# A change to a kernel

A Trainium2 kernel in Tile. Each change is traced through the code before it is run; then its result is given, and at the end why.

## The inputs

From the reference program:

~~~python
kernel_name = 'mk_conv_attn_hybrid_d2_conv_nchw256_76ff1d'
~~~

The reference program's inputs, by name, type and shape:

~~~text
x: float32 [2, 256, 56, 56]
L0_conv_w_qkv1: float32 [768, 256]
L0_conv_w_qkv2: float32 [768, 1, 3, 3]
L0_conv_rpb0: float32 [4, 13, 13]
L0_conv_rpb1: float32 [4, 13, 13]
L0_conv_w_proj: float32 [256, 256]
L1_attn_Wq: float32 [256, 256]
L1_attn_Wk: float32 [256, 256]
L1_attn_Wv: float32 [256, 256]
L1_attn_Wm: float32 [256, 256]
L1_attn_W1: float32 [512, 512]
L1_attn_W2: float32 [512, 256]
L1_attn_g1: float32 [256]
L1_attn_b1: float32 [256]
L1_attn_g2: float32 [256]
L1_attn_b2: float32 [256]
L1_ffn_Wr: float32 [256, 8]
L1_ffn_br: float32 [8]
L1_ffn_ln_g: float32 [8, 256]
L1_ffn_ln_b: float32 [8, 256]
L1_ffn_W1: float32 [8, 256, 1024]
L1_ffn_b1: float32 [8, 1024]
L1_ffn_W2: float32 [8, 1024, 256]
L1_ffn_b2: float32 [8, 256]
~~~

## The kernel

This version passes the check below. Parts that the changes do not touch are left out, as marked.

~~~python
from contextlib import ExitStack
from types import SimpleNamespace
import numpy as np
import concourse.bass as bass
import concourse.tile as tile
from concourse import mybir
from concourse.masks import make_identity
from concourse._compat import with_exitstack
F32 = mybir.dt.float32
AF = mybir.ActivationFunctionType
ALU = mybir.AluOpType
AX = mybir.AxisListType
PSUM = bass.MemoryType.PSUM
DRAM = bass.MemoryType.DRAM
P = 128
B, C, HH, WW = 2, 256, 56, 56
T = HH * WW
TT = 112
NT = T // TT
NF = B * T // 128
G = 448
NG = T // G
NA = -(-T // 128)
# ... lines 24 to 34 left out
E = 8
# ... lines 36 to 39 left out
ST = 256
RG = T * B + ST
NTL = (N * K + E * (ST - 1)) // ST
NIF = 3
NDUM = NTL - N * K // ST
NDT = NTL - E
XW = C + 4
def shape_constants():
    p = np.arange(P)
    g8 = ((p[:, None] // 8 == p[None] // 8) / 8.0).astype(np.float32)
    m32 = (p[:, None] // 32 == p[None] // 32).astype(np.float32)
# ... lines 51 to 68 left out
    fill = np.zeros((E + NDUM, ST, XW), np.float32)
    fill[:, :, C] = N + np.arange(ST)
    return {
        "c_g8": g8,
        "c_m32": m32,
# ... lines 74 to 78 left out
        "c_ebase": np.tile(np.arange(E, dtype=np.float32) * RG, (P, 1)),
        "c_dest": (np.arange(NF)[None] * P + p[:, None]).astype(np.float32),
        "c_fill": fill,
        "c_steps": np.tile(ST * np.arange(1, N // ST + 1, dtype=np.float32), (P, 1)),
# ... lines 83 to 91 left out
def hybrid_kernel(ctx: ExitStack, tc: tile.TileContext, a: dict, out: bass.AP):
    nc = tc.nc
    dram = ctx.enter_context(tc.tile_pool(name="dram", bufs=1, space=DRAM))
    const = ctx.enter_context(tc.tile_pool(name="const", bufs=1))
    ident = const.tile([P, P], F32, name="ident")
    make_identity(nc, ident)
# ... lines 98 to 100 left out
    xs = dram.tile([E * RG + NDUM * ST, XW], F32, name="xs")
    y2 = dram.tile([N + ST, C], F32, name="y2")
    rb = dram.tile([NR], F32, name="rb")
    def rstd_of(pool, var, eps, tag):
        n, m = var.shape
# ... lines 106 to 109 left out
    def norm(out_, in_, mv, rstd, i):
        nc.vector.tensor_scalar(
            out_, in_, mv[:, i, 0:1], rstd[:, i : i + 1], ALU.subtract, ALU.mult
        )
    def scatter(dst, index, src, group, **kw):
        ins = nc.gpsimd.indirect_dma_start(
            out=dst[:, :], out_offset=bass.IndirectOffsetOnAxis(ap=index, axis=0),
            in_=src, in_offset=None, **kw,
        )
        tc.declare_no_dep(ins.ins, group=group, reason="rows of their own")
        tc.add_to_no_dep_group(group, ins.ins)
    evac_n = [0]
    def evac(dst, src):
        evac_n[0] += 1
        if evac_n[0] % 2:
            nc.scalar.copy(dst, src)
        else:
            nc.vector.tensor_copy(dst, src)
# ... lines 128 to 134 stand in the diff
            nc.gpsimd.memset(self.cnt, 0.0)
            xa = self.xa.enter_context(tc.tile_pool(name=f"xa{run}", bufs=1, side="right"))
            self.xT = [xa.tile([P, 2, NA * P], F32, name="xT_a"), None]
            self.shared = xa.tile([P, 2, C], F32, name="shared")
            self.kxs = xa.tile([P, 2, C], F32, name="kxs0")
            self.kc = xa.tile([P, 2], F32, name="kc0")
            self.w_k = xa.tile([P, 2, C], F32, name="w_k")
            nc.gpsimd.dma_start(self.w_k, a["L1_attn_Wk"].rearrange("(k p) o -> p k o", p=P))
            self.b2 = xa.tile([P, C], F32, name="b2")
            nc.gpsimd.dma_start(self.b2, a["L1_attn_b2"].partition_broadcast(P))
            self.one = xa.tile([P, 1], F32, name="one")
            nc.vector.memset(self.one, 1.0)
        def at(self, n0, n):
            h = int(n0 >= NA)
            return self.t[h][:, n0 - h * NA : n0 - h * NA + n, :]
        def turned(self, n0, n):
            h = int(n0 >= NA)
            return self.xT[h][:, :, (n0 - h * NA) * P : (n0 - h * NA + n) * P]
        def load(self, n0, n):
            nc.sync.dma_start(
                self.at(n0, n), td[n0 * P : (n0 + n) * P, :].rearrange("(n p) c -> p n c", p=P)
            )
    def elu1(wk, dst, src, tag, bufs):
        m = wk.tile([P, 512], F32, name=f"elu_{tag}", tag="tmp", bufs=bufs)[:, : src.shape[1]]
        nc.scalar.activation(m, src, AF.Relu, scale=-1.0)
        nc.scalar.activation(m, m, AF.Exp, scale=-1.0)
        nc.vector.scalar_tensor_tensor(dst, src, 0.0, m, ALU.max, ALU.add)
    def stats(sm, t):
        n = t.shape[1]
        st = sm.tile([P, 4, 6], F32, name="st")
        mv = sm.tile([P, 4, 2], F32, name="mv")
# ... lines 166 to 168 left out
        return mv, rstd(sm, mv[:, :n, 1], 1.0)
    def rstd(sm, var, scale):
        n = var.shape[1]
        r = sm.tile([P, 4], F32, name="rs")
        with tc.high_priority():
            nc.vector.tensor_scalar(r[:, :n], var, scale, 1e-5, ALU.mult, ALU.add)
            nc.gpsimd.tensor_tensor(r[:, :n], r[:, :n], mhalf[:, :n], ALU.pow)
        return r
    def keys(tk, wk, sm, ps, bufs, kx, acc, n0, n):
        t = tk.at(n0, n)
        mv, rs = stats(sm, t)
        xt = wk.tile([P, 2, C], F32, name="xt")
        pts = ps.tile([P, 2, 2 * P], F32, name="pts", tag="a")
        for k in range(n):
            norm(xt[:, k, :], t[:, k, :], mv, rs, k)
            for ct in range(2):
                nc.tensor.transpose(
                    pts[:, ct, k * P : (k + 1) * P], xt[:, k, ct * P : (ct + 1) * P], ident
                )
        xT = tk.turned(n0, n)
        evac(xT, pts[:, :, : n * P])
        up = sm.tile([P, 2, 2], F32, name="up")
        nc.vector.tensor_scalar(up[:, 0, :n], rs[:, :n], 1.0, None, ALU.add)
        nc.vector.scalar_tensor_tensor(up[:, 1, :n], mv[:, :n, 0], -1.0, rs[:, :n], ALU.mult, ALU.mult)
        for k in range(n):
            nc.gpsimd.tensor_scalar(
                t[:, k, :], t[:, k, :], up[:, 0, k : k + 1], up[:, 1, k : k + 1], ALU.mult, ALU.add
            )
        nc.gpsimd.tensor_tensor(t, t, tk.b2.unsqueeze(1).to_broadcast([P, n, C]), ALU.add)
        yield
        kp = ps.tile([P, 2, C], F32, name="kp", tag="a")
        for k in range(n):
            for ct in range(2):
                nc.tensor.matmul(
                    kp[:, k, :], xT[:, ct, k * P : (k + 1) * P], tk.w_k[:, ct, :],
                    start=(ct == 0), stop=(ct == 1),
                )
        ks = wk.tile([P, 2, C], F32, name="ks")
        elu1(
            wk, ks[:, :n, :].rearrange("p k c -> p (k c)"), kp[:, :n, :].rearrange("p k c -> p (k c)"),
# ... lines 209 to 211 left out
        for k in range(n):
            p = slice(0, P if n == 2 else P // 2)
            for hg in range(2):
                nc.tensor.matmul(
                    kx[:, hg, :], ks[p, k, hg * P : (hg + 1) * P], xt[p, k, :],
                    start=(n0 + k == 0 and hg == 0), stop=(n0 + k in (NA - 1, NF - 1)), skip_group_check=True,
                )
        if n0 == 0:
            nc.gpsimd.tensor_copy(acc, ks)
        elif n == 2:
            nc.gpsimd.tensor_tensor(acc, acc, ks, ALU.add)
        else:
            h = P // 2
            nc.gpsimd.tensor_tensor(acc[:h, 0, :], acc[:h, 0, :], ks[:h, 0, :], ALU.add)
            nc.gpsimd.tensor_copy(tk.shared[h:, 0, :], ks[h:, 0, :])
            nc.gpsimd.tensor_copy(tk.shared[h:, 1, :], xt[h:, 0, :])
        yield
    def close_keys(tk, ps, kx, acc, kxs, kc):
        evac(kxs, kx)
        pk = ps.tile([P, 2], F32, name="pk", tag="a")
        for hg in range(2):
            for k in range(2):
                nc.tensor.matmul(
                    pk[:, hg : hg + 1], acc[:, k, hg * P : (hg + 1) * P], tk.one,
# ... lines 236 to 241 stand in the diff
        for n0 in range(0, NA, 4):
            tk.load(n0, min(4, NA - n0))
        kx = ps.tile([P, 2, C], F32, name="kx")
        acc = wk.tile([P, 2, C], F32, name="kacc", bufs=1)
        for n0 in range(0, NA, 2):
            for _ in keys(tk, wk, sm, ps, 2, kx, acc, n0, min(2, NA - n0)):
                pass
            yield
        close_keys(tk, ps, kx, acc, tk.kxs, tk.kc)
    yd = [dram.tile([3 * C, T], F32, name=f"yd{b}") for b in range(B)]
    xv = a["x"].rearrange("b (ct p) h w -> b p ct (h w)", p=P)
    rows_of = [((3, n + 3), (0, n + 6), (0, n + 3)) for n in KR]
    cols_of = [((3, KC + 3), (0, KC + 6), (0, KC + 3)), ((3, KC + 3), (0, KC + 3))]
    wide = [sum(n for _, n in c) for c in cols_of]
    fp = [[dram.tile([KC, NH, 21, wide[s]], F32, name=f"fp{s}{k}") for k in range(3)] for s in range(2)]
    def project(dst, x_t, parts, wpr):
        for ct in range(2):
            nc.tensor.matmul(
                dst[:, ct * P : (ct + 1) * P], x_t[:, ct, :], ident,
                start=(ct == 0), stop=False, is_transpose=True, skip_group_check=True,
            )
        for k, (o, s) in enumerate(parts):
# ... lines 264 to 269 stand in the diff
        tbp = ph.enter_context(tc.tile_pool(name="p2t", bufs=1))
        ldp = ph.enter_context(tc.tile_pool(name="p2l", bufs=2))
        kp = ph.enter_context(tc.tile_pool(name="p2k", bufs=3))
        vp = ph.enter_context(tc.tile_pool(name="p2v", bufs=2))
        pp = ph.enter_context(tc.tile_pool(name="p2p", bufs=2))
        ac = ph.enter_context(tc.tile_pool(name="p2ac", bufs=2))
        rp_ = ph.enter_context(tc.tile_pool(name="p2r", bufs=1))
        xp = ph.enter_context(tc.tile_pool(name="p2x", bufs=2))
        cw = cv.enter_context(tc.tile_pool(name="p1w", bufs=1, side="right"))
        yp = cv.enter_context(tc.tile_pool(name="p1y", bufs=2, side="right"))
        sp = cv.enter_context(tc.tile_pool(name="p1s", bufs=2, side="right"))
        ps_s = ph.enter_context(tc.tile_pool(name="p2ps", bufs=2, space=PSUM))
        ps_o = ph.enter_context(tc.tile_pool(name="p2po", bufs=1, space=PSUM))
        ps_c = cv.enter_context(tc.tile_pool(name="p1pc", bufs=2, space=PSUM))
# ... lines 284 to 298 left out
        nc.scalar.dma_start(
            w2, a["L0_conv_w_qkv2"].rearrange("(oc p) one kh kw -> p oc (one kh kw)", p=P)
# ... lines 301 to 308 left out
        def bias_tables():
            for s in range(2):
# ... lines 311 to 328 left out
                if s == 0:
                    stage = [ac.tile([P, 2, 800], F32, name="acc1") for _ in range(2)]
# ... lines 331 to 356 left out
        def convolutions(b):
            st = sp.tile([P, 2, NG, 6], F32, name="st")
            mv = sp.tile([P, 2, 2], F32, name="mv")
# ... lines 360 to 381 left out
            for oc in range(6):
# ... lines 383 to 387 left out
                for hf in range(2):
# ... lines 389 to 392 left out
                        py = ps_c.tile([P, 8, WW], F32, name="py", tag="pc")
# ... lines 394 to 411 left out
                    for tap in range(9):
                        dy, dx = divmod(tap, 3)
                        src = ypad[:, 8 + dy : dy + HH // 2, dx : dx + WW]
# ... lines 415 to 477 left out
        held = {}
# ... lines 479 to 495 left out
        def attend(b):
# ... lines 497 to 501 left out
            def prepare(g):
# ... lines 503 to 508 left out
                for what in range(2):
                    pm = ps_s.tile([P, 2, 512], F32, name="s_ps")
                    for s in range(2):
                        for j in range(4):
                            c0 = what * C + s * P
# ... lines 514 to 552 left out
            def band0(r):
# ... lines 554 to 562 left out
                for hf in range(2):
# ... lines 564 to 566 left out
                    pv = po[:, :, : ni * 31].rearrange("p k (i j) -> p k i j", j=31)
# ... lines 568 to 597 left out
            def band1(r):
# ... lines 599 to 601 left out
                for pi in range(2):
                    for pj in range(2):
# ... lines 604 to 610 left out
                        pv = po[:, :, : (i1 - i0) * 28].rearrange("p k (i j) -> p k i j", j=28)
# ... lines 612 to 622 left out
                        for j, a0, a1 in ((r, i0, e[r + 1]), (r + 1, e[r + 1], i1)):
                            acc = strip1(j)[:, :, :, pi, :].rearrange("p k r (c pj) -> p k r c pj", pj=2)
                            accumulate(
                                acc[:, :, a0 - e[j] : a1 - e[j], :, pj], pv[:, :, a0 - i0 : a1 - i0, :]
                            )
                for j in (r, r + 1) if r == 3 else (r,):
                    n = e[j + 1] - e[j]
                    acc = strips1.pop(j)
                    normalise(acc, acc[:, 0, : n * TT], n * TT)
                    o0f = o0.rearrange("p r c -> p (r c)")
                    for k0 in range(0, n, 2):
# ... lines 634 to 639 left out
                        for k in range(kn):
                            project(
                                pj_[:TT, k, :C], x_s[:, :, k * TT : (k + 1) * TT],
                                [
                                    (o0f[:, (i + k) * TT : (i + k + 1) * TT], 0),
                                    (acc[:, 0, (k0 + k) * TT : (k0 + k + 1) * TT], 1),
# ... lines 646 to 649 left out
                        evac(t_i[:, :kn, :], pj_[:TT, :kn, :C])
# ... lines 651 to 654 left out
                        anchors["tokens"] = st.ins
# ... lines 656 to 661 left out
        at = 0
        def advance(n):
            nonlocal at
            while n > 0 and at < B and need[at] <= done[at]:
                need[at] = next(atts[at], None)
                if need[at] is None:
                    at += 1
                n -= 1
        for b in range(B):
            if b > 0:
                load_x(b)
            for k, blocks_done in enumerate(convolutions(b)):
                if b == 0 and k == 0:
                    with tc.issue_after(anchors["pow"]):
                        bias_tables()
                done[b] = blocks_done
# ... lines 678 to 694 stand in the diff
        with ExitStack() as ph:
            wp = ph.enter_context(tc.tile_pool(name="chk2", bufs=1))
            ps = ph.enter_context(tc.tile_pool(name="chkp", bufs=1, space=PSUM))
            n = NR // P
            r = wp.tile([P, n], F32, name="chk_r")
            nc.sync.dma_start(r, rb.rearrange("(p n) -> p n", p=P))
            ok = wp.tile([P, n], F32, name="chk_ok")
            nc.vector.tensor_scalar(ok, r, 1.0 / DEN_MAX, None, ALU.is_ge)
            nc.vector.tensor_scalar(r, r, 1.0 / DEN_MIN, None, ALU.is_le)
            nc.vector.tensor_tensor(ok, ok, r, ALU.mult)
            okc = wp.tile([P, 1], F32, name="chk_c")
            nc.vector.tensor_reduce(okc, ok, AX.X, ALU.add)
            ones = wp.tile([P, 1], F32, name="chk_o")
            nc.vector.memset(ones, 1.0)
            pc = ps.tile([1, 1], F32, name="chk_p")
# ... lines 710 to 713 left out
    def attention_general(ph):
# ... lines 715 to 720 left out
        sm = ph.enter_context(tc.tile_pool(name="p2s", bufs=4))
        ps_s = ph.enter_context(tc.tile_pool(name="p2ps", bufs=2, space=PSUM))
        ps_p = ph.enter_context(tc.tile_pool(name="p2pp", bufs=2, space=PSUM))
        ps_o = ph.enter_context(tc.tile_pool(name="p2po", bufs=1, space=PSUM))
        ps_m = ph.enter_context(tc.tile_pool(name="p2pm", bufs=1, space=PSUM))
# ... lines 726 to 728 left out
        for s, (rows, n, nm, shift) in enumerate(((2, 56, 12, 1), (4, 28, 10, 3))):
# ... lines 730 to 735 left out
            nc.vector.tensor_copy(
                pad[:, :, 0:13], row.unsqueeze(1).to_broadcast([NH * 13, n, 13])
# ... lines 738 to 742 left out
            rm = bp.tile([TT, rows + 6], F32, name=f"rm{s}")
            nc.sync.dma_start(rm, a[f"c_rm{s}"])
            tb = bp.tile([TT, NH, nm, n], F32, name=f"bt{s}")
            for r in range(rows):
                for h in range(NH):
                    src = bass.AP(
# ... lines 749 to 752 left out
                    nc.sync.dma_start(tb[r * n : (r + 1) * n, h, :, :], src)
            flat = tb.rearrange("p h m c -> p (h m) c")
            nc.vector.tensor_tensor(
                flat, flat, cm.unsqueeze(1).to_broadcast([TT, NH * nm, n]), ALU.add
# ... lines 757 to 767 left out
        def attend(qT, kT, k0, nk, bias, chunks):
            po = ps_o.tile([P, TT], F32, name="po")
            for pr in range(2):
# ... lines 771 to 793 left out
                for j in range(2):
                    h = 2 * pr + j
                    hs = slice(HD * h, HD * (h + 1))
                    pt = ps_p.tile([TT, 4, TT], F32, name="pt")
# ... lines 798 to 813 left out
        for b in range(B):
# ... lines 815 to 821 left out
            for pi in range(2):
                for pj in range(2):
# ... lines 824 to 834 left out
                    pm = ps_m.tile([P, G], F32, name="pm")
# ... lines 836 to 838 left out
                    pm = ps_m.tile([P, G], F32, name="pm")
# ... lines 840 to 846 left out
                    for j0, j1 in ((0, 4), (4, 7)):
                        pm = ps_m.tile([P, G], F32, name="pm")
# ... lines 849 to 884 left out
            for g in range(NG + 1):
                pm = ps_m.tile([P, G], F32, name="pm")
                k_ld = ldp.tile([TT, 8, P], F32, name="k_ld")
                if g < NG:
                    n = min(4, 27 - 4 * g)
                    nc.sync.dma_start(k_ld[:, :n, :], odd[:, 4 * g : 4 * g + n, C : C + P])
                    for j in range(n):
                        nc.tensor.transpose(pm[:, j * TT : (j + 1) * TT], k_ld[:, j, :], ident[:TT, :TT])
                    c0 = WW + g * G
                    evac(kT[:, c0 : c0 + n * TT], pm[:, : n * TT])
                else:
                    for j, r in enumerate((0, HH - 1)):
                        nc.sync.dma_start(k_ld[:WW, j, :], ytok[r * WW : (r + 1) * WW, C : C + P])
                        nc.tensor.transpose(pm[:, j * WW : (j + 1) * WW], k_ld[:WW, j, :], ident[:WW, :WW])
                        evac(kT[:, r * WW : (r + 1) * WW], pm[:, j * WW : (j + 1) * WW])
            qall = ytok.rearrange("(j p) f -> p j f", p=TT)
            qT = None
            for i in range(NT):
                if i % 4 == 0:
                    q_ld = ldp.tile([TT, 7, P], F32, name="q_ld")
                    nc.sync.dma_start(q_ld[:, 0:4, :], qall[:, i : i + 4, 0:P])
                    pm = ps_m.tile([P, G], F32, name="pm")
                    for j in range(4):
                        nc.tensor.transpose(pm[:, j * TT : (j + 1) * TT], q_ld[:, j, :], ident[:TT, :TT])
                    qT = qp.tile([P, 7, TT], F32, name="qT0", tag="qT")
                    nc.scalar.mul(qT[:, 0:4, :].rearrange("p j t -> p (j t)"), pm, SCALE)
# ... lines 911 to 928 left out
                pj_ = ps_m.tile([TT, C], F32, name="pj", tag="pm")
# ... lines 930 to 933 left out
    def layer1(ctx, tk):
        run, cnt = tk.run, tk.cnt
        rtp = ctx.enter_context(tc.tile_pool(name=f"rtb{run}", bufs=1))
        tk.t[1] = rtp.tile([P, NF - NA, C], F32, name="t_b")
        groups = [(4 * i, 4) for i in range(6)] + [(24, 1)] + [(25 + 4 * i, 4) for i in range(6)]
        order = groups[:6] + groups[7:12] + [(24, 1), (45, 2), (47, 2)]
        for n0, n in groups[7:]:
            tk.load(n0, n)
        with ExitStack() as ph:
            wp = ph.enter_context(tc.tile_pool(name="p3w", bufs=1))
            wk = ph.enter_context(tc.tile_pool(name="p3k", bufs=2))
            sm = ph.enter_context(tc.tile_pool(name="p3s", bufs=3))
            ps_k = ph.enter_context(tc.tile_pool(name="p3pk", bufs=1, space=PSUM))
            ps_a = ph.enter_context(tc.tile_pool(name="p3pa", bufs=2, space=PSUM))
            ps_q = ph.enter_context(tc.tile_pool(name="p3pq", bufs=2, space=PSUM))
            ps_h = ph.enter_context(tc.tile_pool(name="p3ph", bufs=3, space=PSUM))
            def load(name, src, shape):
                w = wp.tile(shape, F32, name=name)
                nc.gpsimd.dma_start(w, src)
# ... lines 953 to 965 stand in the diff
            dest = load("dest", a["c_dest"], [P, NF])
            ones = wp.tile([P, P], F32, name="ones")
            nc.gpsimd.memset(ones, 1.0)
            g1b1 = wp.tile([P, 2, 2], F32, name="g1b1")
            with nc.allow_non_contiguous_dma(reason="512 values"):
                for k, name in enumerate(("L1_attn_g1", "L1_attn_b1")):
                    nc.gpsimd.dma_start(
                        g1b1[:, :, k : k + 1], a[name].rearrange("(ct p one) -> p ct one", p=P, one=1)
# ... lines 974 to 997 stand in the diff
                nc.scalar.activation(sq, src, AF.Square, accum_out=ss)
            def turn(pts, k, src):
                for ct in range(2):
                    nc.tensor.transpose(pts[ct][:, k * P : (k + 1) * P], src[:, ct * P : (ct + 1) * P], ident)
            def bc(x, n):
                return x.unsqueeze(2).to_broadcast([x.shape[0], x.shape[1], n])
            def parts(n0, n):
# ... lines 1005 to 1043 stand in the diff
                qz = wk.tile([P, 2, 512], F32, name="qz")
                for hg in range(2):
# ... lines 1046 to 1052 stand in the diff
                yield
                for hg in range(2):
# ... lines 1055 to 1061 stand in the diff
                    nc.vector.tensor_tensor(qz[:, hg, :w], qz[:, hg, :w], z[:, :w], ALU.mult)
                out.append(qz)
                yield
            def over(z, d, eps):
                w = d.shape[1]
                dt = wk.tile([P, 512], F32, name="dt", tag="tmp", bufs=4)
                nc.vector.transpose(dt[:, :w], d)
                r = sm.tile([P, 16], F32, name="rz")[:, : w // 32]
                nc.vector.tensor_scalar(
                    r, dt[:, :w].rearrange("p (n k) -> p n k", k=32)[:, :, 0], eps, None, ALU.add
                )
                nc.vector.reciprocal(r, r)
                nc.vector.transpose(z.rearrange("p (n k) -> p n k", k=32), bc(r, 32))
            def message(n0, n, qz, out):
                mns = []
                ss = sm.tile([P, 4], F32, name="ssm")
                for k0 in range(0, n, 2):
                    pm = ps_h.tile([P, 2, C], F32, name="pm", tag="h")
                    for k in range(min(2, n - k0)):
                        for b, c0, c1 in parts(n0, n):
                            p, at = (slice(c0, c1), 0) if n == 1 else (slice(0, P), (k0 + k) * P)
# ... lines 1083 to 1089 stand in the diff
                        rms(pm[:, k, :], ss[:, k0 + k : k0 + k + 1])
                    rs = rstd(sm, ss[:, k0 : k0 + kn], 1.0 / C)
                    mn = wk.tile([P, 2, C], F32, name="mn", bufs=3)
                    for k in range(kn):
                        nc.scalar.mul(mn[:, k, :], pm[:, k, :], rs[:, k : k + 1])
                        mns.append(mn[:, k, :])
                yield
                pts = [ps_q.tile([P, 512], F32, name="mts", tag="q") for _ in range(2)]
                for k in range(n):
                    turn(pts, k, mns[k])
                m2T = wk.tile([P, 2, 512], F32, name="m2T")
                for ct in range(2):
                    evac(m2T[:, ct, : n * P], pts[ct][:, : n * P])
                out.append(m2T)
                yield
            def feed_forward(n0, n, m2T):
                w = n * P
                xT = tk.turned(n0, n)
                hT = wk.tile([P, 4, 512], F32, name="hTl")
                for oc in range(4):
                    p1 = ps_h.tile([P, 512], F32, name="p1", tag="h")
                    for k in range(4):
                        rhs = xT[:, k, :] if k < 2 else m2T[:, k - 2, :w]
                        nc.tensor.matmul(
                            p1[:, :w], fw1[:, k, oc * P : (oc + 1) * P], rhs, start=(k == 0), stop=(k == 3)
                        )
                    nc.scalar.activation(hT[:, oc, :w], p1[:, :w], AF.Relu, bias=hb[:, oc : oc + 1])
                    yield
                ss = sm.tile([P, 4], F32, name="ssf")
                for k0 in range(0, n, 2):
                    kn = min(2, n - k0)
                    py = ps_h.tile([P, 2, C], F32, name="py", tag="h")
                    for k in range(kn):
                        c0 = (k0 + k) * P
                        for kk in range(4):
                            nc.tensor.matmul(
                                py[:, k, :], hT[:, kk, c0 : c0 + P], fw2[:, kk, :],
# ... lines 1127 to 1130 left out
                    rs = rstd(sm, ss[:, k0 : k0 + kn], 1.0 / C)
                    u = wk.tile([P, 2, C], F32, name="u")
                    for k in range(kn):
                        nc.vector.scalar_tensor_tensor(
                            u[:, k, :], py[:, k, :], rs[:, k : k + 1], g2, ALU.mult, ALU.mult
                        )
                    tt = tk.at(n0 + k0, kn)
# ... lines 1138 to 1142 left out
            def top_two(lg, scale, row, n):
                mx = sm.tile([P, 4], F32, name="mx")[:, :n]
                p = sm.tile([P, 4, E], F32, name="prob")[:, :n]
                iob = iota.unsqueeze(1).to_broadcast([P, n, E])
                nc.vector.tensor_tensor(p, lg, bc(scale, E), ALU.mult)
                nc.vector.tensor_tensor(p, p, brb.unsqueeze(1).to_broadcast([P, n, E]), ALU.add)
                nc.vector.tensor_reduce(mx, p, AX.X, ALU.max)
                nc.vector.tensor_tensor(p, p, bc(mx, E), ALU.subtract)
# ... lines 1151 to 1170 left out
                nc.vector.tensor_tensor(row[:, :n, C + 1], ms[1], r, ALU.mult)
                nc.vector.tensor_tensor(ms[0], ms[0], ms[1], ALU.subtract)
                nc.vector.tensor_tensor(row[:, :n, C + 2], ms[0], r, ALU.mult)
                return ohs
            spare = []
            def route(n0, n):
                t = tk.at(n0, n)
                with tc.high_priority():
                    mv, rs = stats(sm, t)
                    rs = rs[:, :n]
                    u = sm.tile([P, 4], F32, name="u4")[:, :n]
                    nc.vector.tensor_tensor(u, mv[:, :n, 1], rs, ALU.mult)
                    nc.vector.tensor_tensor(u, u, rs, ALU.mult)
                    nc.vector.tensor_scalar(u, u, 1e-5, None, ALU.add)
                    rs2 = sm.tile([P, 4], F32, name="rs2")[:, :n]
                    nc.gpsimd.tensor_tensor(rs2, u, mhalf[:, :n], ALU.pow)
                sd2 = sm.tile([P, 4], F32, name="sd2")[:, :n]
                nc.vector.tensor_tensor(sd2, u, rs2, ALU.mult)
                nc.vector.tensor_tensor(rs, rs, rs2, ALU.mult)
                row = spare.pop() if spare else wk.tile([P, 4, XW], F32, name="row")
# ... lines 1191 to 1193 left out
                pts = [ps_a.tile([P, 512], F32, name="pts", tag="a") for _ in range(2)]
# ... lines 1195 to 1198 left out
                x2T = tk.turned(n0, n)
                for ct in range(2):
                    evac(x2T[:, ct, :], pts[ct][:, : n * P])
                yield
                pl = ps_a.tile([P, 4, E], F32, name="pl", tag="a")
# ... lines 1204 to 1210 left out
                m = sm.tile([P, 4, E], F32, name="chosen")
                nc.vector.tensor_tensor(m[:, :n], ohs[0], ohs[1], ALU.add)
                before = sm.tile([P, 4, E], F32, name="before")
# ... lines 1214 to 1218 left out
                pp = ps_a.tile([P, 4, E], F32, name="pp", tag="a")
                nc.tensor.matmul(pp[:, :n], tri, m[:, :n], start=True, stop=False)
                nc.tensor.matmul(pp[:, :n], ones, before[:, :n], start=False, stop=True)
                slot = sm.tile([P, 4, E], F32, name="slot")[:, :n]
                nc.vector.tensor_tensor(slot, pp[:, :n], ebase.unsqueeze(1).to_broadcast([P, n, E]), ALU.add)
                si = sm.tile([P, K, 4], mybir.dt.int32, name="si")
                for k in range(K):
                    sf = sm.tile([P, 4], F32, name=f"sf{k}")[:, :n]
                    nc.vector.tensor_tensor(ohs[k], ohs[k], slot, ALU.mult)
                    nc.vector.tensor_reduce(sf, ohs[k], AX.X, ALU.add)
                    nc.vector.tensor_copy(si[:, k, :n], sf)
                for k in range(n):
# ... lines 1231 to 1237 stand in the diff
            half = slice(P // 2, P)
            nc.gpsimd.tensor_copy(acc[half, 0, :], tk.shared[half, 0, :])
            for hg in range(2):
                nc.tensor.matmul(
                    kx[:, hg, :], tk.shared[half, 0, hg * P : (hg + 1) * P], tk.shared[half, 1, :],
                    start=(hg == 0), stop=False, skip_group_check=True,
# ... lines 1244 to 1249 stand in the diff
                    on = {"p": on.get("r", iter(()))}
                    if s < ng:
                        on["q"] = queries(*order[s], qzs)
                    if 1 <= s < ng + 1:
                        on["m"] = message(*order[s - 1], qzs.pop(0), m2Ts)
                    if 2 <= s < ng + 2:
# ... lines 1256 to 1271 stand in the diff
            w1p = ph.enter_context(tc.tile_pool(name="p4w1", bufs=3, reuse_waits="tile"))
            w2p = ph.enter_context(tc.tile_pool(name="p4w2", bufs=3, reuse_waits="tile"))
            xp = ph.enter_context(tc.tile_pool(name="p4x", bufs=3))
            hp = ph.enter_context(tc.tile_pool(name="p4h", bufs=2))
            ps_h = ph.enter_context(tc.tile_pool(name="p4ph", bufs=4, space=PSUM))
            ps_y = ph.enter_context(tc.tile_pool(name="p4py", bufs=2, space=PSUM))
            ps_t = ph.enter_context(tc.tile_pool(name="p4pt", bufs=2, space=PSUM))
            def load(name, src, shape):
                w = wp.tile(shape, F32, name=name)
                nc.scalar.dma_start(w, src)
                return w
            sel = wp.tile([P, 4 + NJ, E], F32, name="sel")
# ... lines 1284 to 1286 left out
            ebase = load("ebase4", a["c_ebase"], [P, E])
            steps = load("steps", a["c_steps"], [P, N // ST])
            cum = load("cum", a["c_cum"], [P, E, E])
            tnum = load("tnum", a["c_tile"], [P, NDT])
            enum = load("enum", a["c_e"], [P, E])
# ... lines 1292 to 1297 left out
            def make_tables():
                ones = wp.tile([P, P], F32, name="ones4")
                nc.vector.memset(ones, 1.0)
                pc = ps_t.tile([P, E], F32, name="pc", tag="pt")
                nc.tensor.matmul(pc, ones, cnt, start=True, stop=True)
                ce = wp.tile([P, E], F32, name="ce")
                nc.vector.tensor_copy(ce, pc)
                endf = wp.tile([P, E], F32, name="endf")
                nc.vector.tensor_scalar(endf, ce, float(ST), None, ALU.max)
                nc.vector.tensor_tensor(endf, endf, ebase, ALU.add)
                endi = wp.tile([P, E], mybir.dt.int32, name="endi")
                nc.vector.tensor_copy(endi, endf)
                ns = N // ST
                gt = wp.tile([P, E, ns], F32, name="gt")
                nc.vector.tensor_tensor(
                    gt, ce.unsqueeze(2).to_broadcast([P, E, ns]),
                    steps.unsqueeze(1).to_broadcast([P, E, ns]), ALU.is_gt,
                )
                nt = wp.tile([P, E], F32, name="nt")
                nc.vector.tensor_reduce(nt, gt, AX.X, ALU.add)
                nc.vector.tensor_tensor(cum, cum, nt.unsqueeze(1).to_broadcast([P, E, E]), ALU.mult)
                incl = wp.tile([P, E], F32, name="incl")
                nc.vector.tensor_reduce(incl, cum, AX.X, ALU.add)
                last = wp.tile([P, 1], mybir.dt.int32, name="last")
                nc.vector.tensor_copy(last, incl[:, E - 1 : E])
                ge = wp.tile([P, NDT, E], F32, name="ge")
                nc.vector.tensor_tensor(
                    ge, tnum.unsqueeze(2).to_broadcast([P, NDT, E]),
                    incl.unsqueeze(1).to_broadcast([P, NDT, E]), ALU.is_ge,
                )
                et = wp.tile([P, NDT], F32, name="et")
                nc.vector.tensor_reduce(et, ge, AX.X, ALU.add)
                nc.vector.tensor_scalar(et, et, float(E - 1), None, ALU.min)
                etm = wp.tile([P, NDT], F32, name="etm")
# ... lines 1332 to 1338 left out
                rt = wp.tile([P, NDT], F32, name=f"rt{run}")
# ... lines 1340 to 1357 left out
            def fetch(t):
# ... lines 1359 to 1364 left out
                rows = xs[t * RG : t * RG + ST, :] if t < E else xs[bass.ds(r, ST), :]
# ... lines 1366 to 1382 left out
            def expert_tile(t):
# ... lines 1384 to 1411 left out
                for j in range(NJ):
                    p1 = ps_h.tile([P, ST], F32, name="ph")
# ... lines 1414 to 1427 left out
                nc.vector.tensor_tensor(yt, py, b2e.unsqueeze(1).to_broadcast([P, 2, C]), ALU.add)
                for h in range(2):
                    nc.gpsimd.tensor_scalar(
                        yt[:, h, :], yt[:, h, :], eq[:, h : h + 1], 1.0, ALU.mult, ALU.mult
                    )
                    scatter(y2, idi[:, h : h + 1], yt[:, h, :], f"y2{run}.{t}", compute_op=ALU.add)
# ... lines 1434 to 1445 left out
            for n0, n in groups:
# ... lines 1447 to 1450 left out
                for ct in range(2):
                    pt = ps_t.tile([P, 512], F32, name="pto", tag="pt")
                    for k in range(n):
                        nc.tensor.transpose(
                            pt[:, k * P : (k + 1) * P], yr[:, k, ct * P : (ct + 1) * P], ident
                        )
                    o_sb = xp.tile([P, 512], F32, name="o_sb")
                    evac(o_sb[:, : n * P], pt[:, : n * P])
                    for b in range(B):
                        c0, c1 = max(n0 * P, b * T), min((n0 + n) * P, (b + 1) * T)
                        if c0 < c1:
                            nc.scalar.dma_start(
                                ov[b, ct, :, c0 - b * T : c1 - b * T], o_sb[:, c0 - n0 * P : c1 - n0 * P]
                            )
        tk.rt.close()
    with ExitStack() as ph:
        tokens = front(ph)
    bad = check_sums()
    with ExitStack() as ph:
        layer1(ph, tokens)
    bad = nc.values_load(
        bad[0:1, 0:1], min_val=0, max_val=1, skip_runtime_bounds_check_because="a comparison's result"
    )
# ... lines 1474 to 1485 stand in the diff
    "L1_attn_Wq", "L1_attn_Wk", "L1_attn_Wv", "L1_attn_Wm", "L1_attn_W1", "L1_attn_W2",
    "L1_attn_g1", "L1_attn_b1", "L1_attn_g2", "L1_attn_b2",
    "L1_ffn_Wr", "L1_ffn_br", "L1_ffn_W1", "L1_ffn_W2", "L1_ffn_b2",
]
_TURNED = {
    "w_qkv1_t": "L0_conv_w_qkv1",
    "w_proj_t": "L0_conv_w_proj",
    "ln_g_t": "L1_ffn_ln_g",
    "ln_b_t": "L1_ffn_ln_b",
    "b1_t": "L1_ffn_b1",
}
def kernel(**inputs):
# ... lines 1498 to 1504 left out
    aps = {
        n[3:]: nc.dram_tensor(n, v.shape, mybir.dt.from_np(v.dtype), kind="ExternalInput").ap()
# ... lines 1507 to 1513 left out
~~~

## The check

Each version is built for the chip and then run in the instruction-level simulator with its race detector on. The run must end, and the outputs must be finite and agree with the reference within bounds. A version can fail by a data race, a semaphore race, a deadlock, NaN or inf, wrong values, a read of memory that it has not written, or a refusal by the build. The simulator fills memory that was never written with NaN and refuses most reads of bytes that still belong to an earlier tile. Tile gives a tile its slot at its first write; tiles of one tag take their slots in the order in which the code first writes them, while other ready work may be reordered; a deadlock over slots is found when the kernel is built. The race detector takes semaphore waits and drains, with what follows from them, as order. Queue order serves between TensorE's matmuls and transposes, except in the row-tile case below; on another engine it does not order a compute instruction's write after an earlier compute instruction's read, whatever the distance. It also counts as data races, when nothing orders them, two engines on one PSUM bank and 32-partition quadrant, reads included; two matmuls from different row tiles of one tiling mode into one bank and quadrant; and two Pool instructions in which different Q7 cores both read or both write the same 16 partitions, the cores being counted from each operand's start partition. A wait on an engine's compute instruction covers its earlier compute instructions. Most reads of SBUF or PSUM bytes last written under another tensor's name are refused, padding included.

## Change 1, to the kernel above

~~~diff
--- before.py
+++ after.py
@@ -128,7 +128,7 @@
     class Tokens:
         def __init__(self, run):
             self.run = run
-            self.rt, self.xa, self.kw = ExitStack(), ExitStack(), ExitStack()
+            self.rt, self.xa, self.kw, self.xb = (ExitStack() for _ in range(4))
             rt = self.rt.enter_context(tc.tile_pool(name=f"rt{run}", bufs=1, side="right"))
             self.t = [rt.tile([P, NA, C], F32, name="t_a"), None]
             self.cnt = rt.tile([P, E], F32, name="cnt")
@@ -236,6 +236,57 @@
                     start=(k == 0), stop=(k == 1),
                 )
         nc.vector.tensor_copy(kc, pk)
+    def centre(sm, w):
+        n = w.shape[1]
+        m = sm.tile([P, 4], F32, name="wmean")
+        nc.vector.tensor_reduce(m[:, :n], w, AX.X, ALU.add)
+        nc.vector.tensor_scalar(m[:, :n], m[:, :n], 1.0 / C, None, ALU.mult)
+        nc.vector.tensor_tensor(w, w, m[:, :n].unsqueeze(2).to_broadcast([P, n, C]), ALU.subtract)
+    def merged(tk, sm, ps, b, kxs, kc, kxt, kvt):
+        ksm, mw = tk.ksm[b], tk.mw[b]
+        for hg in range(2):
+            nc.vector.tensor_scalar(ksm[hg], tk.m32, kc[:, hg : hg + 1], None, ALU.mult)
+        pt = ps.tile([P, 512], F32, name="kxt", tag="a")
+        for ct in range(2):
+            for hg in range(2):
+                nc.tensor.transpose(
+                    pt[:, (2 * ct + hg) * P : (2 * ct + hg + 1) * P],
+                    kxs[:, hg, ct * P : (ct + 1) * P], ident,
+                )
+        evac(kxt, pt)
+        kxt = kxt.rearrange("p (ct hg d) -> p ct hg d", ct=2, hg=2)
+        pv = ps.tile([P, 512], F32, name="kvt", tag="a")
+        for hg in range(2):
+            for ct in range(2):
+                nc.tensor.matmul(
+                    pv[:, hg * P : (hg + 1) * P], tk.w_v[:, ct, hg * P : (hg + 1) * P],
+                    kxt[:, ct, hg, :], start=(ct == 0), stop=(ct == 1),
+                )
+        for hg in range(2):
+            nc.vector.tensor_tensor(kvt[:, hg, :], pv[:, hg * P : (hg + 1) * P], tk.m32, ALU.mult)
+        pm = ps.tile([P, 512], F32, name="mwp", tag="a")
+        for hg in range(2):
+            nc.tensor.matmul(
+                pm[:, hg * C : (hg + 1) * C], kvt[:, hg, :], tk.w_m[:, hg, :], start=True, stop=True
+            )
+        evac(mw.rearrange("p hg c -> p (hg c)"), pm)
+        centre(sm, mw)
+    def first_merged(tk, ps):
+        xb = tk.xb.enter_context(tc.tile_pool(name=f"xb{tk.run}", bufs=1, side="right", reuse_waits="tile"))
+        def load(name, shape, src):
+            w = xb.tile(shape, F32, name=name)
+            nc.gpsimd.dma_start(w, src)
+            return w
+        tk.w_v, tk.w_m, tk.w_q = (
+            load(f"w_{n}", [P, 2, C], a[f"L1_attn_W{n}"].rearrange("(k p) o -> p k o", p=P)) for n in "vmq"
+        )
+        tk.m32 = load("m32", [P, P], a["c_m32"])
+        tk.ksm = {0: [xb.tile([P, P], F32, name=f"ksm0{hg}") for hg in range(2)]}
+        tk.mw = {0: xb.tile([P, 2, C], F32, name="mw0")}
+        with tc.tile_pool(name=f"xc{tk.run}", bufs=1, side="right", reuse_waits="tile") as xc:
+            kxt = xc.tile([P, 512], F32, name="kxt_a")
+            kvt = xc.tile([P, 2, P], F32, name="kvt_a")
+            merged(tk, xc, ps, 0, tk.kxs, tk.kc, kxt, kvt)
     def first_keys(tk, ps):
         wk = tk.kw.enter_context(tc.tile_pool(name=f"p3e{tk.run}", bufs=2, side="right"))
         sm = tk.kw.enter_context(tc.tile_pool(name=f"p3f{tk.run}", bufs=3, side="right"))
@@ -264,6 +315,9 @@
             nc.tensor.matmul(
                 dst, o, wpr[:, s, :], start=False, stop=(k == len(parts) - 1), skip_group_check=True
             )
+    def fill_first():
+        for e in range(E):
+            nc.scalar.dma_start(xs[e * RG : e * RG + ST, :], a["c_fill"][e])
     def front(ph):
         cv = ExitStack()
         bp = ph.enter_context(tc.tile_pool(name="p2b", bufs=1))
@@ -678,17 +732,17 @@
                 advance(PACE[b])
         with tc.issue_after(anchors["store"]):
             nc.scalar.dma_start(y2[N : N + ST, :], a["c_fill"][0, :, 0:C])
-            for e in range(E):
-                nc.scalar.dma_start(xs[e * RG : e * RG + ST, :], a["c_fill"][e])
+            fill_first()
             for i in range(NDUM):
                 nc.scalar.dma_start(xs[E * RG + i * ST : E * RG + (i + 1) * ST, :], a["c_fill"][E + i])
         cv.close()
         ps_e = ph.enter_context(tc.tile_pool(name="p3pe", bufs=1, space=PSUM))
         tokens = Tokens(0)
         for _ in first_keys(tokens, ps_e):
-            advance(3)
+            advance(2)
+        tokens.kw.close()
+        first_merged(tokens, ps_e)
         advance(10**6)
-        tokens.kw.close()
         return tokens
     def check_sums():
         cp = ctx.enter_context(tc.tile_pool(name="chk", bufs=1))
@@ -953,13 +1007,9 @@
                 return w
             def rows(name):
                 return a[name].rearrange("(k p) o -> p k o", p=P)
-            w_v = load("w_v", rows("L1_attn_Wv"), [P, 2, C])
-            w_q = load("w_q", rows("L1_attn_Wq"), [P, 2, C])
-            w_m = load("w_m", rows("L1_attn_Wm"), [P, 2, C])
             fw1 = load("fw1", rows("L1_attn_W1"), [P, 4, 2 * C])
             fw2 = load("fw2", rows("L1_attn_W2"), [P, 4, C])
             wr = load("wr", rows("L1_ffn_Wr"), [P, 2, E])
-            m32 = load("m32", a["c_m32"], [P, P])
             iota = load("iota", a["c_iota"], [P, E])
             tri = load("tri", a["c_tri"], [P, P])
             ebase = load("ebase", a["c_ebase"], [P, E])
@@ -974,24 +1024,21 @@
                     )
             g2 = load("g2", a["L1_attn_g2"].partition_broadcast(P), [P, C])
             brb = load("brb", a["L1_ffn_br"].partition_broadcast(P), [P, E])
-            def centre(w):
-                n = w.shape[1]
-                m = sm.tile([P, 4], F32, name="wmean")
-                nc.vector.tensor_reduce(m[:, :n], w, AX.X, ALU.add)
-                nc.vector.tensor_scalar(m[:, :n], m[:, :n], 1.0 / C, None, ALU.mult)
-                nc.vector.tensor_tensor(w, w, m[:, :n].unsqueeze(2).to_broadcast([P, n, C]), ALU.subtract)
-            centre(fw2)
-            hb_ps = ps_h.tile([P, 512], F32, name="hb", tag="h")
-            for oc in range(4):
+            centre(sm, fw2)
+            hb = wp.tile([P, 4], F32, name="hb_sb")
+            def hidden_bias():
+                hb_ps = ps_h.tile([P, 512], F32, name="hb", tag="h")
+                for oc in range(4):
+                    for k in range(2):
+                        nc.tensor.matmul(
+                            hb_ps[:, oc : oc + 1], fw1[:, 2 + k, oc * P : (oc + 1) * P], g1b1[:, k, 1:2],
+                            start=(k == 0), stop=(k == 1),
+                        )
+                nc.vector.tensor_copy(hb, hb_ps[:, 0:4])
                 for k in range(2):
-                    nc.tensor.matmul(
-                        hb_ps[:, oc : oc + 1], fw1[:, 2 + k, oc * P : (oc + 1) * P], g1b1[:, k, 1:2],
-                        start=(k == 0), stop=(k == 1),
-                    )
-            hb = wp.tile([P, 4], F32, name="hb_sb")
-            nc.vector.tensor_copy(hb, hb_ps[:, 0:4])
-            for k in range(2):
-                nc.vector.tensor_scalar(fw1[:, 2 + k, :], fw1[:, 2 + k, :], g1b1[:, k, 0:1], None, ALU.mult)
+                    nc.vector.tensor_scalar(fw1[:, 2 + k, :], fw1[:, 2 + k, :], g1b1[:, k, 0:1], None, ALU.mult)
+            tk.ksm[1] = [wp.tile([P, P], F32, name=f"ksm1{hg}") for hg in range(2)]
+            tk.mw[1] = wp.tile([P, 2, C], F32, name="mw1")
             tk.xT[1] = wp.tile([P, 2, (NF - NA) * P], F32, name="xT_b")
             def rms(src, ss):
                 sq = wk.tile([P, C], mybir.dt.bfloat16, name="sq", bufs=1)
@@ -1005,39 +1052,6 @@
                 if n > 1:
                     return [(n0 // 25, 0, n * P)]
                 return [(0, 0, P // 2), (1, P // 2, P)]
-            def merged(b, kxs, kc):
-                ksm = [wp.tile([P, P], F32, name=f"ksm{b}{hg}") for hg in range(2)]
-                mw = wp.tile([P, 2, C], F32, name=f"mw{b}")
-                for hg in range(2):
-                    nc.vector.tensor_scalar(ksm[hg], m32, kc[:, hg : hg + 1], None, ALU.mult)
-                pt = ps_a.tile([P, 512], F32, name="kxt", tag="a")
-                for ct in range(2):
-                    for hg in range(2):
-                        nc.tensor.transpose(
-                            pt[:, (2 * ct + hg) * P : (2 * ct + hg + 1) * P],
-                            kxs[:, hg, ct * P : (ct + 1) * P], ident,
-                        )
-                kxt = wk.tile([P, 512], F32, name="kxt_sb", tag="tmp", bufs=4)
-                evac(kxt, pt)
-                kxt = kxt.rearrange("p (ct hg d) -> p ct hg d", ct=2, hg=2)
-                pv = ps_a.tile([P, 512], F32, name="kvt", tag="a")
-                kvt = wk.tile([P, 2, C], F32, name="kvt_sb", tag="u")[:, :, 0:P]
-                for hg in range(2):
-                    for ct in range(2):
-                        nc.tensor.matmul(
-                            pv[:, hg * P : (hg + 1) * P], w_v[:, ct, hg * P : (hg + 1) * P],
-                            kxt[:, ct, hg, :], start=(ct == 0), stop=(ct == 1),
-                        )
-                    nc.vector.tensor_tensor(kvt[:, hg, :], pv[:, hg * P : (hg + 1) * P], m32, ALU.mult)
-                pm = ps_a.tile([P, 512], F32, name="mwp", tag="a")
-                for hg in range(2):
-                    nc.tensor.matmul(
-                        pm[:, hg * C : (hg + 1) * C], kvt[:, hg, :], w_m[:, hg, :], start=True, stop=True
-                    )
-                evac(mw.rearrange("p hg c -> p (hg c)"), pm)
-                centre(mw)
-                return ksm, mw
-            sums = {}
             def queries(n0, n, out):
                 xT = tk.turned(n0, n)
                 w = n * P
@@ -1046,7 +1060,7 @@
                     pq = ps_q.tile([P, 512], F32, name="pq", tag="q")
                     for ct in range(2):
                         nc.tensor.matmul(
-                            pq[:, :w], w_q[:, ct, hg * P : (hg + 1) * P], xT[:, ct, :],
+                            pq[:, :w], tk.w_q[:, ct, hg * P : (hg + 1) * P], xT[:, ct, :],
                             start=(ct == 0), stop=(ct == 1),
                         )
                     elu1(wk, qz[:, hg, :w], pq[:, :w], "q", 4)
@@ -1055,7 +1069,7 @@
                     pd = ps_q.tile([P, 512], F32, name="pd", tag="q")
                     for b, c0, c1 in parts(n0, n):
                         nc.tensor.matmul(
-                            pd[:, c0:c1], sums[b][0][hg], qz[:, hg, c0:c1], start=True, stop=True
+                            pd[:, c0:c1], tk.ksm[b][hg], qz[:, hg, c0:c1], start=True, stop=True
                         )
                     z = wk.tile([P, 512], F32, name="z")
                     over(z[:, :w], pd[:, :w], 1e-6)
@@ -1083,7 +1097,7 @@
                             for hg in range(2):
                                 nc.tensor.matmul(
                                     pm[p, k, :], qz[:, hg, at + p.start : at + p.stop],
-                                    sums[b][1][:, hg, :], start=(hg == 0), stop=(hg == 1),
+                                    tk.mw[b][:, hg, :], start=(hg == 0), stop=(hg == 1),
                                 )
                     kn = min(2, n - k0)
                     for k in range(kn):
@@ -1231,7 +1245,6 @@
                     for kk in range(K):
                         scatter(xs, si[:, kk, k : k + 1], row[:, k, :], f"xs{run}")
                 yield
-            sums[0] = merged(0, tk.kxs, tk.kc)
             kx = ps_k.tile([P, 2, C], F32, name="kx")
             acc = tk.kxs
             nc.gpsimd.memset(acc, 0.0)
@@ -1244,6 +1257,8 @@
                 )
             ng = len(order)
             qzs, m2Ts = [], []
+            second = list(range(NA, NF, 2))
+            turns = "quvuqwvuwvw", "mquvumwvquwvw", "mqfpufmuqfurfvrfvfv"
             with tc.manual_schedule(engines={mybir.EngineType.PE}):
                 on = {}
                 for s in range(ng + 4):
@@ -1256,16 +1271,21 @@
                         on["f"] = feed_forward(*order[s - 2], m2Ts.pop(0))
                     if 3 <= s < ng + 3:
                         on["r"] = route(*order[s - 3])
-                    if s < 6:
-                        for k in range(2):
-                            on["uv"[k]] = keys(tk, wk, sm, ps_a, 4, kx, acc, groups[7 + s][0] + 2 * k, 2)
-                    for part in "mqfpufmuqfurfvrfvfv" if s < ng else "mfffpmfrfrff":
+                    if s < 5:
+                        for part in "uvw" if s < 2 else "uv":
+                            on[part] = keys(tk, wk, sm, ps_a, 4, kx, acc, second.pop(0), 2)
+                    for part in turns[min(s, 2)] if s < ng else "mfffpmfrfrff":
                         next(on.get(part, iter(())), None)
-                    if s == 5:
+                    if s == 1:
+                        hidden_bias()
+                    if s == 4:
                         kxs = wk.tile([P, 2, C], F32, name="kxs", tag="u")
                         kc = sm.tile([P, 2], F32, name="kc")
                         close_keys(tk, ps_a, kx, acc, kxs, kc)
-                        sums[1] = merged(1, kxs, kc)
+                        kxt = wk.tile([P, 512], F32, name="kxt_sb", tag="tmp", bufs=4)
+                        kvt = wk.tile([P, 2, C], F32, name="kvt_sb", tag="u")[:, :, 0:P]
+                        merged(tk, sm, ps_a, 1, kxs, kc, kxt, kvt)
+        tk.xb.close()
         tk.xa.close()
         with ExitStack() as ph:
             wp = ph.enter_context(tc.tile_pool(name="p4w", bufs=1, reuse_waits="tile"))
@@ -1474,12 +1494,15 @@
     with tc.If(bad > 0):
         with ExitStack() as ph:
             attention_general(ph)
+        fill_first()
         with ExitStack() as ph:
             tokens = Tokens(1)
             with ExitStack() as eph:
-                for _ in first_keys(tokens, eph.enter_context(tc.tile_pool(name="p3pe", bufs=1, space=PSUM))):
+                ps_e = eph.enter_context(tc.tile_pool(name="p3pe", bufs=1, space=PSUM))
+                for _ in first_keys(tokens, ps_e):
                     pass
-            tokens.kw.close()
+                tokens.kw.close()
+                first_merged(tokens, ps_e)
             layer1(ph, tokens)
 _SAME = [
     "x", "L0_conv_w_qkv2", "L0_conv_rpb0", "L0_conv_rpb1",
~~~

### Trace

1. Hunks in order.
   - `Tokens`: a fourth ExitStack, `xb`.
   - `centre`, `merged`, `first_merged` become outer functions. `first_merged` opens right-side pools `xb` and `xc`, loads `w_v`, `w_m`, `w_q`, `m32`, and uses PSUM tag "a" of the caller's `ps`.
   - `fill_first`: the eight `xs` fills as a function.
   - `front`: `advance(2)`, an earlier `kw.close()`, then `first_merged`.
   - `layer1`: four loads removed, `centre(sm, fw2)`, `hidden_bias` deferred, `tk.ksm[1]` and `tk.mw[1]` in `wp`, old `merged` and `sums` removed, reads moved to `tk.w_q`, `tk.ksm`, `tk.mw`.
   - PE loop: `second`, `turns`, up to three `keys` generators (u, v, w) for s < 2, two for s = 2..4, closing at s = 4.
   - `tk.xb.close()` before `tk.xa.close()`; in the `If`, `fill_first()` and `first_merged`.

2. Pool nesting on the right: `rt`, `xa`, then `p3e` and `p3f` in `kw`. `close_keys` is the tail of `first_keys`, so it runs before the `for` ends. Then `tokens.kw.close()` pops p3f and p3e, `xb` and `xc` go on top of `xa`, and `xc` leaves at the end of its `with`. Later `tk.xb.close()`, `tk.xa.close()`, `tk.rt.close()` run in reverse order. The nesting is sound.

3. Space in `front`. p3e holds xt 2 x 2048, ks 2 x 2048, tmp 2 x 2048 and kacc 2048: 14336 bytes per partition. xb holds 3 x 2048 + 512 + 2 x 512 + 2048 = 9728; xc holds 2048 + 1024 plus a padded `wmean`, about 3.1 KB. The sum is below what p3e alone used. In `layer1` the same tiles leave `wp` as enter `xb`. No growth there.

4. Does `merged` in `front` stall on the one-slot PSUM tag "a"? `kxt` (512 fp32, one bank) is written by four transposes and read by `evac(kxt, pt)`; `kvt` comes after that; its two products are read by the vector multiplies before `pm` is first written. Each tile's last reader precedes the next tile's first write and depends on nothing later. Splitting the multiply loop from the matmul loop only removes an alternation. `tk.kxs` and `tk.kc` were written by `close_keys`; `m32` and the weights by Pool-queue DMAs under the same names. Closed.

5. Flags. `queries` reads `tk.ksm[0]` at s = 0, written in `front`. `tk.ksm[1]` and `tk.mw[1]` are written at s = 4; the first b = 1 group in `order` is index 6, queried at s = 6. `hidden_bias` runs at the end of s = 1, and `feed_forward` starts at s = 2, so `hb` and the scaled `fw1` exist by then. Closed.

6. Counts. NA = 25, NF = 49, so `second` holds 25, 27, ..., 47: 12 entries. Three each at s = 0, 1 and two each at s = 2, 3, 4 give 6 + 6 = 12. The last, 47, carries k = 1, where n0 + k = 48 = NF - 1 sets `stop`. `turns[min(s, 2)]` has two q's per turn, matching two yields in `queries`, and two m's at s = 1 for `message`, whose second `next` appends to `m2Ts`. Closed.

7. Stages of `keys`. The first ends at the `yield` after the transposes of `xt`. The second makes `kp` and `ks`. The `kx` matmuls then read both `ks[p, k, ...]` and `xt[p, k, :]`, and a `yield` ends it. Lines 209 to 211 are left out between `elu1(` and the `kx` loop; they must finish the call with its tag, `bufs` and bracket. Both the old string (u three times, v three times) and the new one give each generator three turns, which fits a yield there, with `kx` in the third stage. That yield is inferred from the turn counts, not printed.

8. How many `xt` tiles are live at s = 0? The string "quvuqwvuwvw" runs: q1, u1, v1, u2, q2, w1, v2, u3, w2, v3, w3. `xt = wk.tile([P, 2, C], F32, name="xt")` has no `bufs` of its own, and in `layer1` `wk` is `p3k` with `bufs=2`. u1 takes slot 0 (n0 = 25), v1 takes slot 1 (n0 = 27), w1 wants a third (n0 = 29). Is slot 0 free by w1?

9. The last reader of u's `xt` is `nc.tensor.matmul(kx[:, hg, :], ks[...], xt[p, k, :], ...)`, in u3. u2 issues only the `kp` matmuls and the two-pass `elu1`. So w1's first `norm(xt[:, k, :], ...)` on VectorE waits for u3's four TensorE matmuls.

10. Can u3 run first? The loop stands in `with tc.manual_schedule(engines={mybir.EngineType.PE})`, which by its name holds PE to code order; the turn strings set that order. In that order w1's `nc.tensor.transpose(pts..., xt[:, k, ...], ident)` precedes u3's `kx` matmuls. The transposes wait for w's `norm`; `norm` waits for slot 0; slot 0 waits for u3's matmuls; these stand behind w1's transposes in the PE order. v's slot 1 is no way out: it is freed only by v3, later still. The cycle closes. The old string ran u, u, u before v, v, v, so at most one `xt` was held across stages.

11. s = 1, "mquvumwvquwvw", has w1 before u3 as well. From s = 2, u finishes before v. The `ks` tag is not the trouble: w2 comes after u3, so two slots suffice. `pts` and `kp` leave by evacuation on ACT or DVE and do not need later PE work; `tmp` has four slots and is used within a stage.

12. `fill_first` in the `If` rewrites `xs` tiles from `c_fill` before the second run's scatters, and the first fill keeps its place under `issue_after`. Ordinary DRAM tile tracking covers both. Nothing found.

13. Weighing. Merging early, the moved weights, the pool nesting and the counts hold. The third generator in flight meets a two-slot `xt` tag at the very first turn, on every schedule that keeps PE in code order, and a slot cycle is found when the kernel is built. Remaining doubt lies in the left-out lines 209 to 211: without a yield there, u2 would release `xt` before w1. The forecast is a slot deadlock.

Verdict before the run: it deadlocks (chance of passing: 21 in 100).

### Result

The version deadlocked.

~~~text
DeadlockException: Deadlock detected!
Tile xt_5815 (needed by I-5817, InstTensorScalarPtr from kernel.py::111) is waiting for a slot of tag 'xt' (without tag= or offset=, a tile's tag is its name) of pool 'p3k' (bufs=2); all of that tag's slots are held by xt_5737, xt_5761.
Tile mv_5983 (needed by I-5985, InstBNStatsAggregate from kernel.py::168) is waiting for a slot of tag 'mv' (without tag= or offset=, a tile's tag is its name) of pool 'p3s' (bufs=3); all of that tag's slots are held by mv_5807, mv_5912, mv_5936.
Tile st_6351 (needed by I-6353, InstBNStats from kernel.py::167) is waiting for a slot of tag 'st' (without tag= or offset=, a tile's tag is its name) of pool 'p3s' (bufs=3); all of that tag's slots are held by st_5982, st_6126, st_6216.
If the tiles on a line above must be live at the same time, raise bufs= for their tag or give some of them another tag.
  line 1533, in kernel: with tile.TileContext(nc) as tc:
~~~

## Trying a fix

Steps 8 to 11 found it: xt_5815 is the w tile, xt_5737 and xt_5761 those of u and v, in p3k's two slots; the mv and st lines likely follow. Moving w1 behind u3 in both strings keeps three generators and needs no SBUF.

~~~diff
--- before.py
+++ after.py
@@ -1259,5 +1259,5 @@
             qzs, m2Ts = [], []
             second = list(range(NA, NF, 2))
-            turns = "quvuqwvuwvw", "mquvumwvquwvw", "mqfpufmuqfurfvrfvfv"
+            turns = "quvuqvuwvww", "mquvumvquwvww", "mqfpufmuqfurfvrfvfv"
             with tc.manual_schedule(engines={mybir.EngineType.PE}):
                 on = {}
~~~

In both strings u3, the last reader of u's xt, now precedes w1 in PE order, so two xt slots suffice; w2 still follows u3, so two ks slots do too. Each generator keeps three turns, q two and m two. The space total is unchanged. The remaining risk is a fault hidden until now: the deferred hidden_bias, the second merge at s = 4, or a race or reuse fault in the new right-side pools. Chance of passing: 72 in 100.

The patched version passed the check.

The run confirms that the new order breaks the slot cycle and that the forecast risks raised no objection; the patched version was not run on a chip. It cures the fault for the check, keeping three generators a turn, but at most two are in flight at once, since w1 no longer runs ahead of u3. Naming `bufs=3` for `xt` is another place, untested, at 2048 bytes per partition in each of `p3e` and `p3k`, since `keys` serves both. That turn three holds `kx` rests on left-out lines 209 to 211.

## Why change 1 failed

A tile's first write needs a free slot of its tag, and a slot is free only after its tile's last use. The message gives the slot count; the code gives the order, since a PE queue held to code order cannot run a later release first. Before the change, two generators a turn met two `xt` slots, and u's three turns came before v's, so the two were never in flight together.

On a chip. The build stops while the instructions are being ordered, so no program exists and nothing reaches a chip.

The trace in hindsight. The forecast of a slot deadlock was right, and steps 8 to 11 decided it. Step 7 inferred a yield in left-out lines by counting turns; the message, with two `xt` held and a third waiting, agrees with that. Step 10 read the effect of `manual_schedule` from its name, which the two runs also support: changing the turn order alone removed the deadlock.

To carry over. When a hand-ordered turn string lets another generator start, count for each tag how many tiles, the oldest included, are first written before the oldest one's last use in that order, and compare the count with the tag's `bufs`, which is the pool's unless the tile names its own. A larger count deadlocks where an instruction held ahead of that last use needs the tile that waits and no other slot of the tag is freed ahead of that instruction.
